# A change to a kernel

A Trainium2 kernel in raw Bass. Each change is traced through the code before it is run; then its result is given, and at the end why.

## The inputs

From the reference program:

~~~python
kernel_name = 'mk_adaln_attn_ffn_d1_seqx_r4_480c71'
~~~

The reference program's inputs, by name, type and shape:

~~~text
x: float32 [32, 64, 256]
cond_256: float32 [32, 64]
L0_cond_rms_w: float32 [256]
L0_cond_wg_W: float32 [256, 8]
L0_cond_wg_b: float32 [8]
L0_cond_gg_W: float32 [64, 8]
L0_cond_gg_b: float32 [8]
L0_cond_W1: float32 [8, 256, 512]
L0_cond_b1: float32 [8, 512]
L0_cond_W2: float32 [8, 512, 512]
L0_cond_b2: float32 [8, 512]
L0_cond_W3: float32 [8, 512, 256]
L0_cond_b3: float32 [8, 256]
L0_attn_Wv: float32 [256, 256]
L0_attn_bv: float32 [256]
L0_attn_Wo: float32 [256, 256]
L0_attn_bo: float32 [256]
L0_cond2_Wq: float32 [256, 256]
L0_cond2_Wk: float32 [256, 256]
L0_cond2_Wv: float32 [256, 256]
L0_cond2_Wo: float32 [256, 256]
L0_cond2_g1w: float32 [256, 64]
L0_cond2_g1b: float32 [256]
L0_cond2_b1w: float32 [256, 64]
L0_cond2_b1b: float32 [256]
L0_cond2_g2w: float32 [256, 64]
L0_cond2_g2b: float32 [256]
L0_cond2_b2w: float32 [256, 64]
L0_cond2_b2b: float32 [256]
L0_cond2_gate_w: float32 [1024, 256]
L0_cond2_hid_w: float32 [1024, 256]
L0_cond2_out_w: float32 [256, 1024]
L0_ffn_slot_query: float32 [1, 16, 256]
L0_ffn_d_Wq: float32 [256, 256]
L0_ffn_d_Wk: float32 [256, 256]
L0_ffn_d_Wv: float32 [256, 256]
L0_ffn_d_Wo: float32 [256, 256]
L0_ffn_d_bq: float32 [256]
L0_ffn_d_bk: float32 [256]
L0_ffn_d_bv: float32 [256]
L0_ffn_d_bo: float32 [256]
L0_ffn_c_Wq: float32 [256, 256]
L0_ffn_c_Wk: float32 [256, 256]
L0_ffn_c_Wv: float32 [256, 256]
L0_ffn_c_Wo: float32 [256, 256]
L0_ffn_c_bq: float32 [256]
L0_ffn_c_bk: float32 [256]
L0_ffn_c_bv: float32 [256]
L0_ffn_c_bo: float32 [256]
L0_ffn_e_ln_g: float32 [16, 256]
L0_ffn_e_ln_b: float32 [16, 256]
L0_ffn_e_W1: float32 [16, 256, 1024]
L0_ffn_e_b1: float32 [16, 1024]
L0_ffn_e_Wg: float32 [16, 256, 1024]
L0_ffn_e_bg: float32 [16, 1024]
L0_ffn_e_W2: float32 [16, 1024, 256]
L0_ffn_e_b2: float32 [16, 256]
~~~

## The kernel

This version passes the check below. Parts that the changes do not touch are left out, as marked.

~~~python
from contextlib import ExitStack
import numpy as np
import concourse.bass as bass
from concourse import mybir
ALU = mybir.AluOpType
ACT = mybir.ActivationFunctionType
F32 = mybir.dt.float32
F32R = mybir.dt.float32r
BF16 = mybir.dt.bfloat16
U32 = mybir.dt.uint32
I32 = mybir.dt.int32
AX_X = mybir.AxisListType.X
P = 128
NB, S, D = 32, 64, 256
T = NB * S
TT = T // P
KD = D // P
DC = 64
E1, M1 = 8, 512
KM = M1 // P
SLOT = 256
NT = (2 * T + E1 * (SLOT - 1)) // SLOT
# ... lines 23 to 25 left out
NH, DH = 16, 16
HC = P // DH
FH = 1024
NS = 16
EPS = 1e-6
LN_EPS = 1e-5
SCALE = float(DH) ** -0.5
PB = 2 * P
NBODY = T // PB
W_V1, W_O1, W_Q2, W_K2, W_V2, W_DQ, W_DK, W_DV, W_DO, W_CQ, W_CK, W_CV, W_CO = range(13)
ROW_BV1, ROW_BO1, ROW_DBO, ROW_CBO = range(4)
COL_BV1, COL_DBQ, COL_DBK, COL_DBV, COL_CBQ, COL_CBK, COL_CBV = range(7)
class Env:
    pass
def scope(nc, ctx, tag):
    def sb(name, shape, dt=F32):
        return ctx.enter_context(nc.sbuf_tensor(f"{tag}_{name}", shape, dt))
    def ps(name, shape, dt=F32):
        return ctx.enter_context(nc.psum_tensor(f"{tag}_{name}", shape, dt))
    sems = []
    def sem(name):
        sems.append(nc.alloc_semaphore(name=f"{tag}_{name}"))
        return sems[-1]
    @ctx.callback
    def _():
        if sems:
            nc.clear_and_free_semaphores(sems)
            nc.all_engine_barrier()
    return sb, ps, sem
def bc(ap, axis, n):
    shape = list(ap.shape)
    return ap.unsqueeze(axis).to_broadcast(shape[:axis] + [n] + shape[axis:])
def mm3(nc, out, ah, al, bh, bl, start, stop):
    nc.tensor.matmul(out, ah, bh, start=start, stop=False)
    nc.tensor.matmul(out, al, bh, start=False, stop=False)
    return nc.tensor.matmul(out, ah, bl, start=False, stop=stop)
def f32(ap):
    return ap.bitcast(F32)
# ... lines 64 to 67 left out
        sb, ps, sem = scope(nc, ctx, "route")
# ... lines 69 to 74 left out
        xT = sb("xT", [P, KD, T])
        sq = [w.raw[1][0][:, t * D:(t + 1) * D] for t in range(4)] + [w.raw[1][1][:, t * D:(t + 1) * D] for t in range(8)] + [w.raw[1][2][:, t * D:(t + 1) * D] for t in range(4)]
        ss = sb("ss", [P, TT])
# ... lines 78 to 83 left out
        oh = sb("oh", [P, 2, TT, E1])
# ... lines 85 to 105 left out
        pC = ps("pC", [P, TT, E1])
        pL = ps("pL", [P, 512])
        pR = ps("pR", [P, TT, E1])
        pS = ps("pS", [P, TT, E1])
# ... lines 110 to 123 left out
        block = ctx.enter_context(nc.Block())
# ... lines 125 to 140 left out
        def _(pool):
            pool.dma_start(g.tri[:, :], dr.tri).then_inc(const_in, 16)
            pool.dma_start(g.rev[:, :], dr.rev).then_inc(const_in, 16)
            pool.dma_start(g.headmask[:, :], dr.headmask).then_inc(const_in, 16)
            pool.wait_ge(small_in, 16 * 7)
            pool.dma_start(w.hi[0][1][:, :], dr.w[1][0]).then_inc(w.w2h_in[0], 16)
# ... lines 147 to 308 left out
    sb, _, sem = scope(nc, ctx, "moew")
# ... lines 310 to 319 left out
def experts(nc, g, dr):
    with g.moe_scope, ExitStack() as ctx:
        sb, ps, sem = scope(nc, ctx, "moe")
        w = g.moe_weights
        raw_w, wh, wl = w.raw, w.hi, w.lo
        raw_in, w2h_in, wh_ok, wl_ok = w.raw_in, w.w2h_in, w.hi_ok, w.lo_ok
# ... lines 326 to 333 left out
        ys = [sb(f"ysb{a}", [P, 2, D]) for a in range(2)]
        pX = ps("pX", [P, KD, SLOT])
# ... lines 336 to 346 left out
        block = ctx.enter_context(nc.Block())
# ... lines 348 to 373 left out
            def store(j):
                pool.wait_ge(y_ok, j + 1)
                pool.dma_start(ys_v[j], ys[j % 2][:, :, :]).then_inc(y_out[j % 2], 16)
# ... lines 377 to 496 left out
        def _(dve):
            v = nc.vector
            def weight_low(j, l, part=None):
# ... lines 500 to 506 left out
                else:
                    dve.wait_ge(wh_ok[l], j + 1)
                v.tensor_tensor(wl[a][l][:, n], raw_w[a][l][:, n], f32(wh[a][l][:, n]), ALU.subtract).then_inc(wl_ok[l], 1)
            def x_low(j):
                dve.wait_ge(xh_ok, j + 1)
                v.tensor_tensor(xl[:, :, :], pX[:, :, :], f32(xh[:, :, :]), ALU.subtract).then_inc(xl_ok, 1)
            def hidden_low(j, l, i):
                dve.wait_ge(hh_ok[l], 2 * j + i + 1)
                s = slice(2 * i, 2 * i + 2)
                v.tensor_tensor(hl[l][:, s, :], ht[l][:, s, :], f32(hh[l][:, s, :]), ALU.subtract).then_inc(hl_ok[l], 1)
            def result(j):
# ... lines 518 to 522 left out
                v.tensor_tensor(ys[a][:, :, :], pY[:, :, :], bc(b3[a][:, :], 1, 2), ALU.add).then_inc(y_ok, 1)
# ... lines 524 to 527 left out
            x_low(0)
            for j in range(NT):
                if j > 0:
                    weight_low(j, 1, 1)
                if j > 0:
                    hidden_low(j - 1, 1, 1)
                hidden_low(j, 0, 0)
                hidden_low(j, 0, 1)
                if j + 1 < NT:
                    x_low(j + 1)
                if j > 0:
                    result(j - 1)
                if j + 1 < NT:
                    weight_low(j + 1, 0)
                    weight_low(j + 1, 1, 0)
                    weight_low(j + 1, 2)
# ... lines 544 to 551 stand in the diff
        n_dve = KX_DVE[0 if first else 1]
        NK = KD if first else 1
        wh = [sb(f"wh{n}", [P, KD, D], F32R) for n in range(nw)]
        wl = [sb(f"wl{n}", [P, KD, D], F32R) for n in range(nw)]
        if first:
            rch = [sb(f"rch{a}", [P, 8, 2]) for a in range(2)]
            otm = [sb(f"otm{a}", [P, 8, 2, DH]) for a in range(2)]
            gat = [[sb(f"gat{c}{a}", [P, D]) for a in range(2)] for c in range(2)]
            ya = [[sb(f"ya{c}{a}", [P, D]) for a in range(2)] for c in range(2)]
        else:
            woh = sb("woh", [P, 4, D], F32R)
            wol = sb("wol", [P, 4, D], F32R)
            oh = sb("oh", [P, 4, 2, S], F32R)
            ol = sb("ol", [P, 4, 2, S], F32R)
            junk = [sb(f"junk{a}", [P, D]) for a in range(2)]
            u1 = sb("u1", [P, KD, PB])
            u2 = sb("u2", [P, KD, PB])
        yt = [sb(f"yt{a}", [P, D]) for a in range(2)]
        ih = sb("ih", [P, KD, 4, 2, S], F32R)
        il = sb("il", [P, KD, 4, 2, S], F32R)
        qT = None if first else sb("qT", [P, KD, PB])
        kT = sb("kT", [P, KD, PB])
        kx = sb("kx", [P, KD, HC, PB])
        vst = [sb(f"vst{a}", [P, 8, 2, 2, DH]) for a in range(2)]
        mx = [sb(f"mx{c}", [P, HC]) for c in range(2)]
        sm = [sb(f"sm{c}", [P, HC]) for c in range(2)]
        rc = None if first else [sb(f"rc{c}", [P, HC]) for c in range(2)]
        df = [sb(f"df{c}", [P, HC, S]) for c in range(2)]
        ex = [sb(f"ex{c}", [P, HC, S]) for c in range(2)]
        pn = None if first else [sb(f"pn{c}", [P, HC, S]) for c in range(2)]
        pt = [sb(f"pt{c}", [P, 4, P]) for c in range(2)]
        b0 = ps("b0", [P, 512])
        b1 = ps("b1", [P, 512])
        b2 = ps("b2", [P, 512])
        pS = [ps(f"pS{c}", [P, HC, S]) for c in range(2)]
        pT = [ps(f"pT{c}", [P, 4, P]) for c in range(2)]
        pV = ps("pV", [P, 512])
        pVf = pV[:, :].rearrange("p (j b s) -> p j b s", j=4, b=2)
        pVt = pV[:, :].rearrange("p (j b n) -> p j b n", j=8, b=2)
        wh_ok, wl_ok, vz_ok = sem("wh_ok"), sem("wl_ok"), sem("vz_ok")
        gat_in = [[sem(f"gat_in{c}{a}") for a in range(2)] for c in range(2)]
        ya_ok, yt_ok, x_ps, u1_ok, u2_ok, ih_ok, il_ok = (sem(n) for n in ("ya_ok", "yt_ok", "x_ps", "u1_ok", "u2_ok", "ih_ok", "il_ok"))
        q_ps, k_ps, v_ps, q_sb, k_sb, kx_dve, kx_act, v_sb = (sem(n) for n in ("q_ps", "k_ps", "v_ps", "q_sb", "k_sb", "kx_dve", "kx_act", "v_sb"))
        s_ps, mx_ok, df_ok, ex_ok, sm_ok, rc_ok, pn_ok = (sem(n) for n in ("s_ps", "mx_ok", "df_ok", "ex_ok", "sm_ok", "rc_ok", "pn_ok"))
        pt_ps, pt_sb, pv_ps, oh_ok, ol_ok, o_ps, o_sb, ot_ok, sq_ok = (sem(n) for n in ("pt_ps", "pt_sb", "pv_ps", "oh_ok", "ol_ok", "o_ps", "o_sb", "ot_ok", "sq_ok"))
        ff_in = sem("ff_in")
        o_out = [sem(f"o_out{a}") for a in range(2)]
        block = ctx.enter_context(nc.Block())
# ... lines 600 to 612 left out
        if first:
            @block.sync
            def _(sp):
                def store(i, a):
                    sp.wait_ge(ot_ok, 2 * (2 * i + a) + 2)
                    for b in range(2):
                        sp.dma_start(dr.heads[bass.ds(4 * i + 2 * a + b, 1)].rearrange("o h q d -> (o q) h d"),
                                     otm[a][b * S:(b + 1) * S, :, :, :].rearrange("p j s d -> p (j s) d")).then_inc(o_out[a], 16)
# ... lines 621 to 641 left out
            def combine(i):
                for a in range(2):
                    t = 2 * i + a
                    pool.wait_ge(ya_ok, 2 * t + 2)
                    after(pool, x_ps, i)
                    nc.gpsimd.tensor_tensor(yt[a][:, :], ya[0][a][:, :], ya[1][a][:, :], ALU.add).then_inc(yt_ok, 1)
# ... lines 648 to 658 left out
            def body(i):
                if not closing(i):
                    biased(i + 1)
                softmax_end(2 * i)
                softmax_end(2 * i + 1)
# ... lines 664 to 834 left out
            def exps(t, c):
                act.wait_ge(df_ok, 2 * t + c + 1)
                after(act, pt_ps if first else pn_ok, 2 * t + c - 1)
                nc.scalar.activation(ex[c][:, :, :], df[c][:, :, :], ACT.Exp, scale=SCALE).then_inc(ex_ok, 1)
# ... lines 839 to 849 left out
            def weights(t):
                for c in range(2):
                    act.wait_ge(pt_ps, 2 * t + c + 1)
                    after(act, pv_ps, t)
                    nc.scalar.activation(pt[c][:, :, :], pT[c][:, :, :], ACT.Copy).then_inc(pt_sb, 1)
# ... lines 855 to 910 left out
        def _(dve):
# ... lines 912 to 923 left out
            def low(i):
                src = (b0[:, :] if first else u2[:, :, :].rearrange("p k n -> p (k n)")).rearrange("p (k b s) -> p k b s", k=KD, b=4)
                dve.wait_ge(ih_ok, KD * (i + 1))
                for k in range(KD):
                    last = v.tensor_tensor(il[:, k, :, :, :], bc(src[:, k, :, :], 2, 2), f32(ih[:, k, :, :, :]), ALU.subtract)
                    last.then_inc(il_ok, 1)
# ... lines 930 to 954 left out
            def sums(t, a):
                for c in range(2):
# ... lines 957 to 961 left out
                    if first:
                        after(dve, ot_ok, 2 * t - 2)
                        v.reciprocal(rch[a][:, 4 * c:4 * c + 4, :], sm[c][:, :].rearrange("p (j s) -> p j s", s=2)).then_inc(rc_ok, 1)
                    else:
                        after(dve, pn_ok, n - 1)
                        v.reciprocal(rc[c][:, :], sm[c][:, :]).then_inc(rc_ok, 1)
            def results(t, a):
                if first:
                    dve.wait_ge(pv_ps, t + 1)
                    dve.wait_ge(rc_ok, 2 * t + 2)
                    if not (isinstance(t, int) and t < 2):
                        dve.wait_ge(o_out[a], 16 * (t - a))
                    for b in range(2):
                        r = slice(b * S, (b + 1) * S)
                        v.tensor_tensor(otm[a][r, :, :, :], pVt[r, :, b, :].rearrange("p j (s d) -> p j s d", s=2),
                                        bc(rch[a][r, :, :], 3, DH), ALU.mult).then_inc(ot_ok, 1)
                    return
                dve.wait_ge(oh_ok, 2 * t + 2)
                for b in range(2):
                    v.scalar_tensor_tensor(ol[:, :, b, :], pVf[:, :, b, :], g.batchmask[:, b:b + 1], f32(oh[:, :, b, :]),
                                           ALU.mult, ALU.subtract).then_inc(ol_ok, 1)
            def output(t):
                if first:
                    return
                dve.wait_ge(o_ps, t + 1)
                r = res[:, bass.ds(t, 1), :].rearrange("p o n -> p (o n)")
                v.tensor_tensor(out[:, bass.ds(t, 1), :].rearrange("p o n -> p (o n)"), b2[:, 0:D], r, ALU.add).then_inc(o_sb, 1)
            def body(i):
# ... lines 990 to 992 left out
                values(i, 0)
                if not opening(i):
                    output(2 * i - 2)
                softmax(2 * i)
# ... lines 997 to 999 left out
                if not opening(i):
                    results(2 * i - 1, 1)
                values(i, 1)
                if not closing(i):
                    low(i + 1)
                softmax(2 * i + 1)
                if not opening(i):
                    output(2 * i - 1)
                sums(2 * i + 1, 1)
            weight_low(0)
            if not first:
                weight_low(1)
                adapt(0)
            low(0)
            if not first:
                weight_low(2)
                weight_low(3)
            dve.wait_ge(vz_ok, 2)
            bodies(dve, body)
            results(TT - 2, 0)
            output(TT - 2)
# ... lines 1021 to 1169 stand in the diff
    with ExitStack() as ctx:
        sb, ps, sem = scope(nc, ctx, "ffn")
        wh = [sb(f"wh{n}", [P, KD * FH], F32R) for n in range(3)]
        wl = [sb(f"wl{n}", [P, KD * FH], F32R) for n in range(3)]
        ms = sb("ms", [P, TT])
        rv = sb("rv", [P, TT])
        inv = sb("inv", [P, TT])
        yt = [sb(f"yt{a}", [P, D]) for a in range(2)]
        u1 = sb("u1", [P, KD, 4, S])
        u2 = sb("u2", [P, KD, 4, S])
        ih = [sb(f"ih{a}", [P, KD, PB], F32R) for a in range(2)]
        il = [sb(f"il{a}", [P, KD, PB], F32R) for a in range(2)]
        sg = [sb(f"sg{r}", [P, 2, PB]) for r in range(2)]
        hf = [sb(f"hf{r}", [P, 2, PB]) for r in range(2)]
        hh = [sb(f"hh{r}", [P, 2, PB], F32R) for r in range(2)]
        hl = [sb(f"hl{r}", [P, 2, PB], F32R) for r in range(2)]
        pX = ps("pX", [P, KD, PB])
        pG = [ps(f"pG{r}", [P, 2, PB]) for r in range(2)]
        pH = [ps(f"pH{r}", [P, 2, PB]) for r in range(2)]
        pO = ps("pO", [P, 2, D])
        wh_ok, wl_ok, ms_ok, rv_ok, inv_ok, yt_ok, x_ps, u1_ok, u2_ok, ih_ok, il_ok = (
            sem(n) for n in ("wh_ok", "wl_ok", "ms_ok", "rv_ok", "inv_ok", "yt_ok", "x_ps", "u1_ok", "u2_ok", "ih_ok", "il_ok"))
        g_ps, h_ps, sg_ok, hf_ok, hh_ok, hl_ok, op_ps, o_sb = (
            sem(n) for n in ("g_ps", "h_ps", "sg_ok", "hf_ok", "hh_ok", "hl_ok", "op_ps", "o_sb"))
        block = ctx.enter_context(nc.Block())
        def after(eng, semaphore, value):
            if not (isinstance(value, int) and value <= 0):
                eng.wait_ge(semaphore, value)
        def pairs(eng, body):
# ... lines 1199 to 1208 left out
        def _(pe):
            w_h = [wh[n][:, :].rearrange("p (k m) -> p k m", k=KF if n == 2 else KD) for n in range(3)]
            w_l = [wl[n][:, :].rearrange("p (k m) -> p k m", k=KF if n == 2 else KD) for n in range(3)]
            def turn(i):
                pe.wait_ge(yt_ok, 2 * i + 2)
# ... lines 1214 to 1217 left out
                last.then_inc(x_ps, 1)
            def pair(i, j, a):
# ... lines 1220 to 1223 left out
                for w, bank, left, done in ((0, pG, sg_ok, g_ps), (1, pH, hf_ok, h_ps)):
                    if isinstance(i, int) and i == 0 and j < 2:
                        pe.wait_ge(wh_ok, w + 1)
# ... lines 1227 to 1319 left out
            def low(i, a):
                dve.wait_ge(ih_ok, i + 1)
                v.tensor_tensor(il[a][:, :, :], u2[:, :, :, :].rearrange("p k b s -> p k (b s)"), f32(ih[a][:, :, :]), ALU.subtract).then_inc(il_ok, 1)
# ... lines 1323 to 1331 left out
            def result(i):
                dve.wait_ge(op_ps, MP * i + MP)
                x2 = g.x[:, bass.ds(2 * i, 2), :]
                v.tensor_tensor(x2, pO[:, :, :], x2, ALU.add).then_inc(o_sb, 1)
# ... lines 1336 to 1358 left out
HS = HC * NS
# ... lines 1360 to 1368 left out
        sb, ps, sem = scope(nc, ctx, "slots")
        raw = [g.w_small[:, w] for w in (W_DK, W_CQ, W_DV)]
        wh = [sb(f"wh{n}", [P, KD, D], F32R) for n in range(3)]
        wl = [sb(f"wl{n}", [P, KD, D], F32R) for n in range(3)]
# ... lines 1373 to 1378 left out
        kT = sb("kT", [P, KD, PB])
        qT = sb("qT", [P, KD, PB])
        vt = sb("vt", [P, 2, D])
        mx = sb("mx", [P, KD, 4])
        df = sb("df", [P, KD, 4, S])
        ex = sb("ex", [P, KD, 4, S])
        sm = sb("sm", [P, KD, 4])
        rc = sb("rc", [P, KD, 4])
        pn = sb("pn", [P, KD, 4, S])
        pt = sb("pt", [P, KD, 2, HS])
        own = [sb(f"own{b}", [P, 4, NS, HC]) for b in range(2)]
        pX = ps("pX", [P, KD, PB])
# ... lines 1391 to 1393 left out
        pS = ps("pS", [P, KD, 4, S])
        pT = ps("pT", [P, KD, 2, HS])
        pU = [ps(f"pU{b}", [P, 2, KD, HC, NS]) for b in range(2)]
        wh_ok, wl_ok, sl_in, sq_ps, sq_ok, sx_ok = (sem(n) for n in ("wh_ok", "wl_ok", "sl_in", "sq_ps", "sq_ok", "sx_ok"))
        x_in, x_ps, xh_ok, xl_ok, k_ps, k_sb, q_ps, q_sb, q_out, v_ps, v_sb = (
            sem(n) for n in ("x_in", "x_ps", "xh_ok", "xl_ok", "k_ps", "k_sb", "q_ps", "q_sb", "q_out", "v_ps", "v_sb"))
        s_ps, mx_ok, df_ok, ex_ok, sm_ok, rc_ok, pn_ok, pt_ps, pt_sb, u_ps, own_ok, ot_ok = (
            sem(n) for n in ("s_ps", "mx_ok", "df_ok", "ex_ok", "sm_ok", "rc_ok", "pn_ok", "pt_ps", "pt_sb", "u_ps", "own_ok", "ot_ok"))
        block = ctx.enter_context(nc.Block())
# ... lines 1403 to 1415 left out
            def load(i):
                after(sp, x_ps, i)
                sp.dma_start(xt[:, :, :], g.x[:, bass.ds(2 * i, 2), :]).then_inc(x_in, 16)
            def store(i):
                sp.wait_ge(q_sb, KD * (i + 1))
                sp.dma_start(dr.q[bass.ds(i, 1)].rearrange("o p k n -> p (o k) n"), qT[:, :, :]).then_inc(q_out, 16)
# ... lines 1422 to 1439 left out
            def turn(i):
                pe.wait_ge(x_in, 16 * (i + 1))
                for a in range(2):
                    for k in range(KD):
                        last = nc.tensor.transpose(pX[:, k, a * P:(a + 1) * P], xt[:, a, k * P:(k + 1) * P], g.ident[:, :])
                last.then_inc(x_ps, 1)
# ... lines 1446 to 1520 left out
            def values(i):
                act.wait_ge(v_ps, i + 1)
                after(act, u_ps, i)
                nc.scalar.activation(vt[:, :, :], pVt[:, :, :], ACT.Copy).then_inc(v_sb, 1)
            def weights(i):
                act.wait_ge(pt_ps, i + 1)
                after(act, u_ps, i)
                nc.scalar.activation(pt[:, :, :, :], pT[:, :, :, :], ACT.Copy).then_inc(pt_sb, 1)
# ... lines 1529 to 1558 left out
            def low(i):
                dve.wait_ge(xh_ok, i + 1)
                v.tensor_tensor(xl[:, :, :], pX[:, :, :], f32(xh[:, :, :]), ALU.subtract).then_inc(xl_ok, 1)
# ... lines 1562 to 1595 left out
NG = NB // HC
def slot_norm(nc, g, dr):
    with ExitStack() as ctx:
        sb, ps, sem = scope(nc, ctx, "norm")
# ... lines 1600 to 1606 left out
        ss = sb("ss", [P, NG])
        ms = sb("ms", [P, NG])
        rv = sb("rv", [P, NG])
        inv = sb("inv", [P, NG])
        pO = [ps(f"pO{n}", [P, 2, D]) for n in range(NG // 2)]
        pR = [ps(f"pR{c}", [P, NG, P]) for c in range(KD)]
# ... lines 1613 to 1617 left out
        block = ctx.enter_context(nc.Block())
# ... lines 1619 to 1621 left out
        def _(sp):
            load_up(sp, g, dr, NS - 1, g.extra, g.extra_up)
            load_down(sp, g, dr, NS - 1, g.extra, g.extra_down)
# ... lines 1625 to 1687 left out
        sb, ps, sem = scope(nc, ctx, "sexp")
# ... lines 1689 to 1693 left out
        pA = [ps(f"pA{a}", [P, 512]) for a in range(2)]
        pT = [ps(f"pT{a}", [P, 4, 4, NB]) for a in range(2)]
        pY = [ps(f"pY{a}", [P, 512]) for a in range(2)]
        pR = [ps(f"pR{a}", [P, 512]) for a in range(2)]
        hs_ok, a_ps, uc_ok, t_ps, ub_ok, us_ok, uf_ok, y_ps, yc_ok, r_ps, o_ok = (
            sem(n) for n in ("hs_ok", "a_ps", "uc_ok", "t_ps", "ub_ok", "us_ok", "uf_ok", "y_ps", "yc_ok", "r_ps", "o_ok"))
        block = ctx.enter_context(nc.Block())
# ... lines 1701 to 1713 left out
        def weights(n, j):
            if isinstance(n, int) and n == 0:
                return g.extra, g.extra_up, g.extra_down, 16
            r = (j - 1) % NRING
            return g.ring[r], g.up_in[r], g.down_in[r], (n - 1 - r) * (16 // NRING) + 16
# ... lines 1719 to 1805 left out
            def result(n, j):
                dve.wait_ge(r_ps, n + 1)
                v.tensor_tensor(g.o2T[:, :, bass.ds(expert(n), 1), :].rearrange("p k o b -> p k (o b)"),
                                pR[j % 2][:, 0:KD * NB].rearrange("p (k b) -> p k b", k=KD),
                                g.baseT[:, :, bass.ds(expert(n), 1), :].rearrange("p k o b -> p k (o b)"), ALU.add).then_inc(o_ok, 1)
# ... lines 1811 to 1828 left out
        sb, ps, sem = scope(nc, ctx, "tok")
# ... lines 1830 to 1832 left out
        kx = sb("kx", [P, KD, 4, HC, NS])
        vx = sb("vx", [P, KD, 4, HC, NS])
        vo = sb("vo", [P, 4, KD, D])
        mx = sb("mx", [P, 2, KD, HC])
        df = sb("df", [P, 2, KD, HC, NS])
        ex = sb("ex", [P, 2, KD, HC, NS])
        sm = sb("sm", [P, 2, KD, HC])
        rc = sb("rc", [P, 2, KD, HC])
        pn = sb("pn", [P, 2, KD, HC, NS])
        pt = sb("pt", [P, 2, KD, P])
        xb = sb("xb", [P, 2, D])
        ot = [sb(f"ot{a}", [P, 2, D]) for a in range(2)]
        pVo = [ps(f"pVo{b}", [P, KD, D]) for b in range(4)]
        pS = ps("pS", [P, 2, KD, HC, NS])
        pT = ps("pT", [P, 2, KD, P])
        pO = [ps(f"pO{a}", [P, 2, D]) for a in range(2)]
        kv_ps, kv_sb, kx_ok, vx_ok, vo_ps, vo_sb = (sem(n) for n in ("kv_ps", "kv_sb", "kx_ok", "vx_ok", "vo_ps", "vo_sb"))
        s_ps, mx_ok, df_ok, ex_ok, sm_ok, rc_ok, pn_ok, pt_ps, pt_sb, o_ps, xb_ok, ot_ok = (
            sem(n) for n in ("s_ps", "mx_ok", "df_ok", "ex_ok", "sm_ok", "rc_ok", "pn_ok", "pt_ps", "pt_sb", "o_ps", "xb_ok", "ot_ok"))
        q_in = [sem(f"q_in{a}") for a in range(2)]
        o_out = [sem(f"o_out{a}") for a in range(2)]
        block = ctx.enter_context(nc.Block())
# ... lines 1855 to 1871 left out
            def load(i, a):
                after(sp, s_ps, i - 1)
                sp.dma_start(qt[a][:, :, :], dr.q[bass.ds(i, 1)].rearrange("o p k n -> p (o k) n")).then_inc(q_in[a], 16)
# ... lines 1875 to 1879 left out
            def body(i, a):
                after(pool, ot_ok, i)
                nc.gpsimd.tensor_tensor(xb[:, :, :], g.x1[:, bass.ds(2 * i, 2), :], bc(g.rows[:, ROW_CBO, :], 1, 2), ALU.add).then_inc(xb_ok, 1)
# ... lines 1883 to 1945 left out
            def weights(i):
                act.wait_ge(pt_ps, i + 1)
                after(act, o_ps, i)
                nc.scalar.activation(pt[:, :, :, :], pT[:, :, :, :], ACT.Copy).then_inc(pt_sb, 1)
            def values(i):
                for b in range(2):
                    act.wait_ge(vo_ps, 4 * i + b + 1)
                    after(act, o_ps, i)
                    nc.scalar.activation(vo[:, b, :, :], pVo[b][:, :, :], ACT.Copy).then_inc(vo_sb, 1)
            def store(i, a):
                act.wait_ge(ot_ok, i + 1)
                act.dma_start(dr.out[:, bass.ds(2 * i, 2), :], ot[a][:, :, :]).then_inc(o_out[a], 16)
# ... lines 1958 to 1974 left out
            def masked(i, to, source, done, used, per_body):
                after(dve, used, per_body * i)
                for c in range(KD):
                    v.tensor_tensor(to[:, c, :, :, :], bc(source[:, c, bass.ds(4 * i, 4), :], 2, HC), mask, ALU.mult).then_inc(done, 1)
# ... lines 1979 to 2004 left out
            def result(i, a):
                dve.wait_ge(o_ps, i + 1)
                dve.wait_ge(xb_ok, i + 1)
                if not (isinstance(i, int) and i < 2):
                    dve.wait_ge(o_out[a], 8 * (i - a))
                v.tensor_tensor(ot[a][:, :, :], pO[a][:, :, :], xb[:, :, :], ALU.add).then_inc(ot_ok, 1)
# ... lines 2011 to 2016 left out
    ident = np.eye(P, dtype=np.float32)
# ... lines 2018 to 2022 left out
    headmask = (p[:, None] // DH == np.arange(HC)[None, :]).astype(np.float32)
# ... lines 2024 to 2053 left out
    cols = [a["L0_attn_bv"], a[f + "d_bq"], a[f + "d_bk"], a[f + "d_bv"], a[f + "c_bq"], a[f + "c_bk"], a[f + "c_bv"]]
# ... lines 2055 to 2066 left out
        sb, ps, sem = scope(nc, ctx, "k")
        g = Env()
        g.x = sb("x", [P, TT, D])
        g.x1 = sb("x1", [P, TT, D])
        g.ident = sb("ident", [P, P])
        g.tri = sb("tri", [P, 2 * P])
        g.rev = sb("rev", [P, P])
        g.headmask = sb("headmask", [P, HC])
        g.batchmask = sb("batchmask", [P, 2])
        g.slot = [sb(f"slot{c}", [P, TT], U32) for c in range(2)]
        g.weight = [sb(f"weight{c}", [P, TT]) for c in range(2)]
        g.tile_expert = sb("tile_expert", [P, NT], I32)
        g.w_small = sb("w_small", [P, 13, KD, D])
        g.w_o1 = g.w_small[:, W_O1]
        g.wo4 = sb("wo4", [P, 4, D])
        g.rows = sb("rows", [P, 4, D])
        g.cols = sb("cols", [P, 7, KD])
        g.ada = sb("ada", [P, 4, KD, NB])
        g.inv1 = sb("inv1", [P, TT])
        route(nc, g, dr)
        experts(nc, g, dr)
        g.w_ff = sb("w_ff", [P, 3, KD * FH])
# ... lines 2089 to 2119 left out
    arrays, dr = {}, Env()
# ... lines 2121 to 2123 left out
        dr.__dict__[n] = nc.dram_tensor("in_" + n, v.shape, mybir.dt.from_np(v.dtype), kind="ExternalInput").ap()
    dr.w = [dr.w0, dr.w1, dr.w2]
    dr.xs = nc.dram_tensor("rows_of_experts", (NT * SLOT, D), F32, kind="Internal").ap()
    dr.ys = nc.dram_tensor("results_of_experts", (NT * SLOT, D), F32, kind="Internal").ap()
    dr.heads = nc.dram_tensor("results_of_heads", (NB, NH, S, DH), F32, kind="Internal").ap()
    dr.q = nc.dram_tensor("queries_of_tokens", (NBODY, P, KD, PB), F32, kind="Internal").ap()
    dr.out = nc.dram_tensor("out", (P, TT, D), F32, kind="ExternalOutput").ap()
# ... lines 2131 to 2133 left out
~~~

## The check

Each version is built for the chip and then run in the instruction-level simulator with its race detector on. The run must end, and the outputs must be finite and agree with the reference within bounds. A version can fail by a data race, a semaphore race, a deadlock, NaN or inf, wrong values, a read of memory that it has not written, or a refusal by the build. The simulator fills memory that was never written with NaN and refuses most reads of bytes that still belong to an earlier tile. The race detector takes semaphore waits and drains, with what follows from them, as order. Queue order serves between TensorE's matmuls and transposes, except in the row-tile case below; on another engine it does not order a compute instruction's write after an earlier compute instruction's read, whatever the distance. It also counts as data races, when nothing orders them, two engines on one PSUM bank and 32-partition quadrant, reads included; two matmuls from different row tiles of one tiling mode into one bank and quadrant; and two Pool instructions in which different Q7 cores both read or both write the same 16 partitions, the cores being counted from each operand's start partition. A wait on an engine's compute instruction covers its earlier compute instructions. Most reads of SBUF or PSUM bytes last written under another tensor's name are refused, padding included.

## Change 1, to the kernel above

~~~diff
--- before.py
+++ after.py
@@ -544,8 +544,395 @@
                 hidden_low(j, 1, 0)
             hidden_low(NT - 1, 1, 1)
             result(NT - 1)
+HD1 = DH + 1
+HR = 4
+def s_slot(j):
+    r, c, u = j // 4, j // 2 % 2, j % 2
+    return 4 * c + 2 * r + u
+def scores_of(nc, pS, q, kx, tok0, tokk):
+    last = None
+    for c in range(KD):
+        for r in range(2):
+            rows = slice(64 * r, 64 * r + 64)
+            for b in range(2):
+                last = nc.tensor.matmul(pS[b * S:(b + 1) * S, 8 * r + HR * c:8 * r + HR * c + HR, :],
+                                        q[rows, c, tok0 + b * S:tok0 + (b + 1) * S],
+                                        kx[rows, c, :, tokk + b * S:tokk + (b + 1) * S], start=True, stop=True)
+    return last
+def values_of(nc, bank, xT, w):
+    last = None
+    for b in range(4):
+        for k in range(KD):
+            for u in range(2):
+                last = nc.tensor.matmul(bank[u * S:(u + 1) * S, b, :, :], xT[:, k, b * S:(b + 1) * S],
+                                        w[:, k, :].rearrange("p (j s d) -> p j s d", j=8, s=2)[:, :, u, :], start=k == 0, stop=k == KD - 1)
+    return last
+def results_of(nc, bank, pt, vst, b0):
+    last = None
+    for j in range(8):
+        p = s_slot(j)
+        for b in range(2):
+            last = nc.tensor.matmul(bank[b * S:(b + 1) * S, 2 * p:2 * p + 2, :].rearrange("p s d -> p (s d)"), pt[:, j, b * S:(b + 1) * S],
+                                    vst[:, b0 + b, p, :, :].rearrange("p s d -> p (s d)"), start=True, stop=True)
+    return last
+def attention_first(nc, g, dr):
+    with ExitStack() as ctx:
+        sb, ps, sem = scope(nc, ctx, "attn1")
+        LAG = 2
+        gat = [[sb(f"gat{c}{a}", [P, D]) for a in range(2)] for c in range(2)]
+        ya = [sb(f"ya{a}", [P, D]) for a in range(2)]
+        yt = [sb(f"yt{a}", [P, D]) for a in range(2)]
+        xT = sb("xT", [P, KD, PB])
+        kT = sb("kT", [P, KD, PB])
+        kx = sb("kx", [P, KD, HR, PB])
+        m4 = sb("m4", [P, HR])
+        vst = [sb(f"vst{a}", [P, 4, 8, 2, HD1]) for a in range(2)]
+        mx = [sb(f"mx{a}", [P, NH]) for a in range(2)]
+        df = [sb(f"df{a}", [P, NH, S]) for a in range(2)]
+        ex = [sb(f"ex{a}", [P, NH, S]) for a in range(2)]
+        pt = sb("pt", [P, 8, P])
+        rc = [sb(f"rc{a}", [P, NH]) for a in range(2)]
+        otm = [sb(f"otm{a}", [P, NH, DH]) for a in range(2)]
+        rows = [sb(f"rows{a}", [P, 2, D]) for a in range(2)]
+        rT = sb("rT", [P, KD, PB])
+        xb = [sb(f"xb{a}", [P, 2, D]) for a in range(2)]
+        junk = [sb(f"junk{a}", [P, D]) for a in range(2)]
+        ss = sb("ss", [P, TT])
+        ms = sb("ms", [P, TT])
+        rv = sb("rv", [P, TT])
+        condT = sb("condT", [DC, NB])
+        adaw = sb("adaw", [DC, 4, D])
+        adab = sb("adab", [P, 4, KD])
+        pS = [ps(f"pS{a}", [P, NH, S]) for a in range(2)]
+        pA, pB, pC, pD = (ps(n, [P, 512]) for n in ("pA", "pB", "pC", "pD"))
+        four = lambda bank: bank[:, :].rearrange("p (j n) -> p j n", j=4)
+        two = lambda bank: bank[:, :].rearrange("p (k n) -> p k n", k=2)
+        pV = pC[:, :].rearrange("p (b j d) -> p b j d", b=4, j=8)
+        pR = pA[:, 0:NH * HD1].rearrange("p (h d) -> p h d", h=NH)
+        gat_in = [[sem(f"gat_in{c}{a}") for a in range(2)] for c in range(2)]
+        ya_ok, yt_ok, x_ps, xT_sb, k_ps, k_sb, kx_dve, kx_pool, m4_ok = (
+            sem(n) for n in ("ya_ok", "yt_ok", "x_ps", "xT_sb", "k_ps", "k_sb", "kx_dve", "kx_pool", "m4_ok"))
+        v_ps, v_sb, vz_ok, s_ps, mx_ok, df_ok, ex_ok, pt_ps, pt_sb = (
+            sem(n) for n in ("v_ps", "v_sb", "vz_ok", "s_ps", "mx_ok", "df_ok", "ex_ok", "pt_ps", "pt_sb"))
+        r_ps, rc_ok, ot_ok, rt_ps, rT_sb, o_ps, o_sb, xb_ok, sq_ok = (
+            sem(n) for n in ("r_ps", "rc_ok", "ot_ok", "rt_ps", "rT_sb", "o_ps", "o_sb", "xb_ok", "sq_ok"))
+        ada_in, ada_ps, ada_sb, ms_ok, rv_ok, inv_ok, ff_in = (
+            sem(n) for n in ("ada_in", "ada_ps", "ada_sb", "ms_ok", "rv_ok", "inv_ok", "ff_in"))
+        o_out = [sem(f"o_out{a}") for a in range(2)]
+        rows_in = [sem(f"rows_in{a}") for a in range(2)]
+        block = ctx.enter_context(nc.Block())
+        heads = dr.heads.rearrange("(n b) h (i l) d -> n (b h i) (l d)", b=4, l=S // 4)
+        @block.sync
+        def _(sp):
+            def store(t):
+                sp.wait_ge(ot_ok, t + 1)
+                for b in range(2):
+                    sp.dma_start(dr.heads[2 * t + b:2 * t + b + 1].rearrange("o h q d -> (o q) h d"),
+                                 otm[t % 2][b * S:(b + 1) * S, :, :]).then_inc(o_out[t % 2], 16)
+            def load(i):
+                for a in range(2):
+                    sp.wait_ge(o_out[a], 32 * (i + 1))
+                if i >= 2:
+                    sp.wait_ge(rt_ps, i - 1)
+                sp.dma_start(rows[i % 2][:, :, :], heads[i:i + 1].rearrange("o (s p) c -> p (o s) c", p=P)).then_inc(rows_in[i % 2], 16)
+            sp.dma_start(condT[:, :], dr.condT).then_inc(ada_in, 16)
+            sp.dma_start(adaw[:, :, :], dr.adaw).then_inc(ada_in, 16)
+            sp.dma_start(adab[:, :, :], dr.adab).then_inc(ada_in, 16)
+            for t in range(TT):
+                store(t)
+                if t == 0:
+                    sp.dma_start(g.w_ff[:, :, :], dr.w_ff).then_inc(ff_in, 16)
+                if t % 2 == 0 and t >= 2:
+                    load(t // 2 - 1)
+            load(NBODY - 1)
+            sp.wait_ge(ff_in, 16)
+        @block.gpsimd
+        def _(pool):
+            def gather(i):
+                for a in range(2):
+                    t = 2 * i + a
+                    for c in range(2):
+                        if i > 0:
+                            pool.wait_ge(yt_ok, t - 1)
+                            pool.wait_ge(ya_ok, t - 1)
+                        nc.gpsimd.indirect_dma_start(
+                            out=gat[c][a][:, :], out_offset=None, in_=dr.ys,
+                            in_offset=bass.IndirectOffsetOnAxis(ap=g.slot[c][:, t:t + 1], axis=0)).then_inc(gat_in[c][a], 16)
+            def residual(i):
+                if i >= 2:
+                    pool.wait_ge(o_sb, i - 1)
+                nc.gpsimd.tensor_tensor(xb[i % 2][:, :, :], g.x[:, 2 * i:2 * i + 2, :], bc(g.rows[:, ROW_BO1, :], 1, 2), ALU.add).then_inc(xb_ok, 1)
+            def masked(i):
+                pool.wait_ge(m4_ok, 1)
+                pool.wait_ge(k_sb, 2 * (i + 1))
+                nc.gpsimd.tensor_scalar(kx[:, :, HR - 1, :], kT[:, :, :], m4[:, HR - 1:HR], None, ALU.mult).then_inc(kx_pool, 1)
+            gather(0)
+            for a in range(2):
+                nc.gpsimd.memset(vst[a][:, :, :, :, :], 0.0).then_inc(vz_ok, 1)
+            pool.wait_ge(vz_ok, 2)
+            for a in range(2):
+                for u in range(2):
+                    nc.gpsimd.memset(vst[a][u * S:(u + 1) * S, :, :, u, DH:HD1], 1.0).then_inc(vz_ok, 1)
+            pool.wait_ge(vz_ok, 6)
+            gather(1)
+            masked(0)
+            for i in range(NBODY):
+                if i + 1 < NBODY:
+                    masked(i + 1)
+                if i + 2 < NBODY:
+                    gather(i + 2)
+                if i > 0:
+                    residual(i - 1)
+            residual(NBODY - 1)
+        @block.tensor
+        def _(pe):
+            def turn(i):
+                pe.wait_ge(yt_ok, 2 * i + 2)
+                if i > 0:
+                    pe.wait_ge(v_sb, 2 * i)
+                for a in range(2):
+                    for k in range(KD):
+                        last = nc.tensor.transpose(two(pC)[:, k, a * P:(a + 1) * P], yt[a][:, k * P:(k + 1) * P], g.ident[:, :])
+                last.then_inc(x_ps, 1)
+            def keys(i):
+                pe.wait_ge(xT_sb, i + 1)
+                if i - 1 - LAG >= 0:
+                    pe.wait_ge(o_sb, i - LAG)
+                for m in range(KD):
+                    for k in range(KD):
+                        last = nc.tensor.matmul(two(pD)[:, m, :], g.w_small[:, W_V1, k, m * P:(m + 1) * P], xT[:, k, :], start=k == 0, stop=k == KD - 1)
+                last.then_inc(k_ps, 1)
+            def values(i):
+                pe.wait_ge(xT_sb, i + 1)
+                values_of(nc, pV, xT, g.w_small[:, W_V1]).then_inc(v_ps, 1)
+            def scores(t):
+                i = t // 2
+                pe.wait_ge(k_sb, 2 * (i + 1))
+                pe.wait_ge(kx_dve, (HR - 1) * (i + 1))
+                pe.wait_ge(kx_pool, i + 1)
+                if t >= 2:
+                    pe.wait_ge(df_ok, t - 1)
+                scores_of(nc, pS[t % 2], kT, kx, t % 2 * P, t % 2 * P).then_inc(s_ps, 1)
+            def turn_weights(t):
+                pe.wait_ge(ex_ok, t + 1)
+                for n, bank in enumerate((pA, pB)):
+                    if n == 0 and t > 0:
+                        pe.wait_ge(ot_ok, t)
+                    if n == 1 and t % 2 == 1 and t // 2 >= LAG:
+                        pe.wait_ge(rT_sb, t // 2 - LAG + 1)
+                    for j in range(4):
+                        last = nc.tensor.transpose(four(bank)[:, j, :], ex[t % 2][:, 8 * n + 2 * j:8 * n + 2 * j + 2, :].rearrange("p h k -> p (h k)"), g.ident[:, :])
+                    last.then_inc(pt_ps, 1)
+            def results(t):
+                pe.wait_ge(pt_sb, 2 * t + 2)
+                pe.wait_ge(v_sb, 2 * (t // 2 + 1))
+                results_of(nc, pR, pt, vst[t // 2 % 2], t % 2 * 2).then_inc(r_ps, 1)
+            def turn_rows(i):
+                pe.wait_ge(rows_in[i % 2], 16 * (i // 2 + 1))
+                for s in range(2):
+                    for k in range(KD):
+                        last = nc.tensor.transpose(two(pB)[:, k, s * P:(s + 1) * P], rows[i % 2][:, s, k * P:(k + 1) * P], g.ident[:, :])
+                last.then_inc(rt_ps, 1)
+            def product(i):
+                pe.wait_ge(rT_sb, i + 1)
+                if i + LAG + 1 < NBODY:
+                    pe.wait_ge(k_sb, 2 * (i + LAG + 2))
+                if i > 0:
+                    pe.wait_ge(o_sb, i)
+                for s in range(2):
+                    for k in range(KD):
+                        last = nc.tensor.matmul(two(pD)[:, s, :], rT[:, k, s * P:(s + 1) * P], g.w_o1[:, k, :], start=k == 0, stop=k == KD - 1)
+                last.then_inc(o_ps, 1)
+            turn(0)
+            pe.wait_ge(ada_in, 48)
+            pa = pB[:, 0:4 * KD * NB].rearrange("p (n k b) -> p n k b", n=4, k=KD)
+            for n in range(4):
+                for k in range(KD):
+                    last = nc.tensor.matmul(pa[:, n, k, :], adaw[:, n, k * P:(k + 1) * P], condT[:, :], start=True, stop=True)
+            last.then_inc(ada_ps, 1)
+            keys(0)
+            values(0)
+            turn(1)
+            scores(0)
+            pe.wait_ge(ada_sb, 1)
+            for i in range(NBODY):
+                t = 2 * i
+                scores(t + 1)
+                if i + 1 < NBODY:
+                    keys(i + 1)
+                turn_weights(t)
+                if i + 1 < NBODY:
+                    values(i + 1)
+                results(t)
+                if i >= LAG:
+                    turn_rows(i - LAG)
+                if i + 1 < NBODY:
+                    scores(t + 2)
+                turn_weights(t + 1)
+                if i >= LAG:
+                    product(i - LAG)
+                results(t + 1)
+                if i + 2 < NBODY:
+                    turn(i + 2)
+            for i in range(NBODY - LAG, NBODY):
+                turn_rows(i)
+                product(i)
+        @block.scalar
+        def _(act):
+            def weighted(i):
+                for a in range(2):
+                    t = 2 * i + a
+                    if i > 0:
+                        act.wait_ge(yt_ok, t - 1)
+                    act.wait_ge(gat_in[0][a], 16 * (i + 1))
+                    nc.scalar.activation(ya[a][:, :], gat[0][a][:, :], ACT.Copy, scale=g.weight[0][:, t:t + 1]).then_inc(ya_ok, 1)
+            def tokens_turned(i):
+                act.wait_ge(x_ps, i + 1)
+                if i > 0:
+                    act.wait_ge(v_ps, i)
+                nc.scalar.activation(xT[:, :, :], two(pC), ACT.Copy).then_inc(xT_sb, 1)
+            def keys(i):
+                act.wait_ge(k_ps, i + 1)
+                if i > 0:
+                    act.wait_ge(s_ps, 2 * i)
+                    act.wait_ge(kx_dve, (HR - 1) * i)
+                    act.wait_ge(kx_pool, i)
+                for m in range(KD):
+                    nc.scalar.activation(kT[:, m, :], two(pD)[:, m, :], ACT.Identity, bias=g.cols[:, COL_BV1, m:m + 1]).then_inc(k_sb, 1)
+            def weights(t):
+                for n, bank in enumerate((pA, pB)):
+                    act.wait_ge(pt_ps, 2 * t + n + 1)
+                    if t > 0:
+                        act.wait_ge(r_ps, t)
+                    nc.scalar.activation(pt[:, 4 * n:4 * n + 4, :], four(bank), ACT.Copy).then_inc(pt_sb, 1)
+            def exps(t):
+                act.wait_ge(df_ok, t + 1)
+                if t >= 2:
+                    act.wait_ge(pt_ps, 2 * (t - 1))
+                nc.scalar.activation(ex[t % 2][:, :, :], df[t % 2][:, :, :], ACT.Exp, scale=SCALE).then_inc(ex_ok, 1)
+            def rows_turned(i):
+                act.wait_ge(rt_ps, i + 1)
+                if i > 0:
+                    act.wait_ge(o_ps, i)
+                nc.scalar.activation(rT[:, :, :], two(pB), ACT.Copy).then_inc(rT_sb, 1)
+            def squares(i):
+                act.wait_ge(o_sb, i + 1)
+                for s in range(2):
+                    t = 2 * i + s
+                    if i > 0:
+                        act.wait_ge(sq_ok, t - 1)
+                    nc.scalar.activation(junk[s][:, :], g.x1[:, t, :], ACT.Square, accum_out=ss[:, t:t + 1]).then_inc(sq_ok, 1)
+            weighted(0)
+            tokens_turned(0)
+            keys(0)
+            weighted(1)
+            tokens_turned(1)
+            exps(0)
+            for i in range(NBODY):
+                t = 2 * i
+                if i + 1 < NBODY:
+                    keys(i + 1)
+                weights(t)
+                exps(t + 1)
+                if i >= LAG:
+                    rows_turned(i - LAG)
+                weights(t + 1)
+                if i + 2 < NBODY:
+                    weighted(i + 2)
+                if i + 1 < NBODY:
+                    exps(t + 2)
+                if i + 2 < NBODY:
+                    tokens_turned(i + 2)
+                if i > LAG:
+                    squares(i - LAG - 1)
+            for i in range(NBODY - LAG, NBODY):
+                rows_turned(i)
+                squares(i - 1)
+            squares(NBODY - 1)
+            act.wait_ge(rv_ok, 1)
+            nc.scalar.activation(g.inv1[:, :], rv[:, :], ACT.Sqrt).then_inc(inv_ok, 1)
+        @block.vector
+        def _(dve):
+            v = nc.vector
+            def combine(i):
+                for a in range(2):
+                    t = 2 * i + a
+                    dve.wait_ge(gat_in[1][a], 16 * (i + 1))
+                    dve.wait_ge(ya_ok, t + 1)
+                    if i > 0:
+                        dve.wait_ge(x_ps, i)
+                    v.scalar_tensor_tensor(yt[a][:, :], gat[1][a][:, :], g.weight[1][:, t:t + 1], ya[a][:, :], ALU.mult, ALU.add).then_inc(yt_ok, 1)
+            def masked(i):
+                dve.wait_ge(k_sb, 2 * (i + 1))
+                if i > 0:
+                    dve.wait_ge(s_ps, 2 * i)
+                for s in range(HR - 1):
+                    v.tensor_scalar(kx[:, :, s, :], kT[:, :, :], m4[:, s:s + 1], None, ALU.mult).then_inc(kx_dve, 1)
+            def values(i):
+                dve.wait_ge(v_ps, i + 1)
+                if i == 0:
+                    dve.wait_ge(vz_ok, 6)
+                if i >= 2:
+                    dve.wait_ge(r_ps, 2 * (i - 1))
+                for u in range(2):
+                    r = slice(u * S, (u + 1) * S)
+                    v.tensor_tensor(vst[i % 2][r, :, :, u, 0:DH], pV[r, :, :, :],
+                                    bc(g.rows[r, ROW_BV1, :].rearrange("p (j s d) -> p j s d", j=8, s=2)[:, :, u, :], 1, 4), ALU.add).then_inc(v_sb, 1)
+            def softmax(t):
+                a = t % 2
+                dve.wait_ge(s_ps, t + 1)
+                v.tensor_reduce(mx[a][:, :], pS[a][:, :, :], AX_X, ALU.max).then_inc(mx_ok, 1)
+                dve.wait_ge(mx_ok, t + 1)
+                if t >= 2:
+                    dve.wait_ge(ex_ok, t - 1)
+                v.tensor_tensor(df[a][:, :, :], pS[a][:, :, :], bc(mx[a][:, :], 2, S), ALU.subtract).then_inc(df_ok, 1)
+            def results(t):
+                a = t % 2
+                dve.wait_ge(r_ps, t + 1)
+                v.reciprocal(rc[a][:, :], pR[:, :, DH]).then_inc(rc_ok, 1)
+                dve.wait_ge(rc_ok, t + 1)
+                if t >= 2:
+                    dve.wait_ge(o_out[a], 32 * (t // 2))
+                v.tensor_tensor(otm[a][:, :, :], pR[:, :, 0:DH], bc(rc[a][:, :], 2, DH), ALU.mult).then_inc(ot_ok, 1)
+            def output(i):
+                dve.wait_ge(o_ps, i + 1)
+                dve.wait_ge(xb_ok, i + 1)
+                v.tensor_tensor(g.x1[:, 2 * i:2 * i + 2, :], two(pD), xb[i % 2][:, :, :], ALU.add).then_inc(o_sb, 1)
+            v.tensor_tensor(m4[:, :], g.headmask[:, 0:HR], g.headmask[:, HR:2 * HR], ALU.add).then_inc(m4_ok, 1)
+            dve.wait_ge(m4_ok, 1)
+            combine(0)
+            dve.wait_ge(ada_ps, 1)
+            dve.wait_ge(ada_in, 48)
+            v.tensor_tensor(g.ada[:, :, :, :], pB[:, 0:4 * KD * NB].rearrange("p (n k b) -> p n k b", n=4, k=KD), bc(adab[:, :, :], 3, NB), ALU.add).then_inc(ada_sb, 1)
+            combine(1)
+            masked(0)
+            values(0)
+            softmax(0)
+            for i in range(NBODY):
+                t = 2 * i
+                softmax(t + 1)
+                if i + 1 < NBODY:
+                    masked(i + 1)
+                results(t)
+                if i + 1 < NBODY:
+                    values(i + 1)
+                    softmax(t + 2)
+                if i + 2 < NBODY:
+                    combine(i + 2)
+                if i >= LAG:
+                    output(i - LAG)
+                results(t + 1)
+            for i in range(NBODY - LAG, NBODY):
+                output(i)
+            dve.wait_ge(sq_ok, TT)
+            v.tensor_scalar(ms[:, :], ss[:, :], 1.0 / D, EPS, ALU.mult, ALU.add).then_inc(ms_ok, 1)
+            dve.wait_ge(ms_ok, 1)
+            v.reciprocal(rv[:, :], ms[:, :]).then_inc(rv_ok, 1)
 KX_DVE = (4, 4)
 def self_attention(nc, g, dr, first, w_raw, wo_raw, res, out, ssq):
+    if first:
+        attention_first(nc, g, dr)
+        return
     with ExitStack() as ctx:
         sb, ps, sem = scope(nc, ctx, "attn1" if first else "attn2")
         nw = len(w_raw)
@@ -1021,149 +1408,7 @@
             results(TT - 1, 1)
             output(TT - 1)
 def project_first(nc, g, dr):
-    with ExitStack() as ctx:
-        sb, ps, sem = scope(nc, ctx, "proj")
-        wh = sb("wh", [P, KD, D], F32R)
-        wl = sb("wl", [P, KD, D], F32R)
-        rows = [sb(f"rows{a}", [P, 2, D]) for a in range(2)]
-        oh = [sb(f"oh{a}", [P, KD, PB], F32R) for a in range(2)]
-        ol = [sb(f"ol{a}", [P, KD, PB], F32R) for a in range(2)]
-        xb = [sb(f"xb{a}", [P, 2, D]) for a in range(2)]
-        junk = [sb(f"junk{a}", [P, D]) for a in range(2)]
-        ss = sb("ss", [P, TT])
-        ms = sb("ms", [P, TT])
-        rv = sb("rv", [P, TT])
-        condT = sb("condT", [DC, NB])
-        adaw = sb("adaw", [DC, 4, D])
-        adab = sb("adab", [P, 4, KD])
-        pX = [ps(f"pX{a}", [P, KD, PB]) for a in range(2)]
-        pO = [ps(f"pO{a}", [P, 2, D]) for a in range(2)]
-        pA = ps("pA", [P, 4, KD, NB])
-        wh_ok, wl_ok, x_ps, oh_ok, ol_ok, xb_ok, o_ps, o_sb, sq_ok = (
-            sem(n) for n in ("wh_ok", "wl_ok", "x_ps", "oh_ok", "ol_ok", "xb_ok", "o_ps", "o_sb", "sq_ok"))
-        ada_in, ada_ps, ada_sb, ms_ok, rv_ok, inv_ok = (sem(n) for n in ("ada_in", "ada_ps", "ada_sb", "ms_ok", "rv_ok", "inv_ok"))
-        rows_in = [sem(f"rows_in{a}") for a in range(2)]
-        block = ctx.enter_context(nc.Block())
-        heads = dr.heads.rearrange("(n b) h (i l) d -> n (b h i) (l d)", b=4, l=S // 4)
-        def pairs(eng, body):
-            body(0, 0)
-            body(1, 1)
-            with eng.Fori(1, NBODY // 2) as p:
-                body(2 * p, 0)
-                body(2 * p + 1, 1)
-        def again(i):
-            return not (isinstance(i, int) and i < 2)
-        def tiles(t, i):
-            return t[:, bass.ds(2 * i, 2), :]
-        @block.sync
-        def _(sp):
-            sp.dma_start(condT[:, :], dr.condT).then_inc(ada_in, 16)
-            sp.dma_start(adaw[:, :, :], dr.adaw).then_inc(ada_in, 16)
-            sp.dma_start(adab[:, :, :], dr.adab).then_inc(ada_in, 16)
-            def body(i, a):
-                if again(i):
-                    sp.wait_ge(x_ps, i - 1)
-                sp.dma_start(rows[a][:, :, :], heads[bass.ds(i, 1)].rearrange("o (s p) c -> p (o s) c", p=P)).then_inc(rows_in[a], 16)
-            pairs(sp, body)
-        @block.gpsimd
-        def _(pool):
-            def body(i, a):
-                if again(i):
-                    pool.wait_ge(o_sb, i - 1)
-                nc.gpsimd.tensor_tensor(xb[a][:, :, :], tiles(g.x, i), bc(g.rows[:, ROW_BO1, :], 1, 2), ALU.add).then_inc(xb_ok, 1)
-            pairs(pool, body)
-        @block.tensor
-        def _(pe):
-            def turn(i, a):
-                pe.wait_ge(rows_in[a], 8 * (i - a) + 16)
-                if again(i):
-                    pe.wait_ge(oh_ok, i - 1)
-                    pe.wait_ge(ol_ok, i - 1)
-                for s in range(2):
-                    for k in range(KD):
-                        last = nc.tensor.transpose(pX[a][:, k, s * P:(s + 1) * P], rows[a][:, s, k * P:(k + 1) * P], g.ident[:, :])
-                last.then_inc(x_ps, 1)
-            def product(i, a):
-                pe.wait_ge(oh_ok, i + 1)
-                pe.wait_ge(ol_ok, i + 1)
-                if again(i):
-                    pe.wait_ge(o_sb, i - 1)
-                for s in range(2):
-                    for k in range(KD):
-                        last = mm3(nc, pO[a][:, s, :], oh[a][:, k, s * P:(s + 1) * P], ol[a][:, k, s * P:(s + 1) * P],
-                                   wh[:, k, :], wl[:, k, :], k == 0, k == KD - 1)
-                last.then_inc(o_ps, 1)
-            turn(0, 0)
-            pe.wait_ge(wh_ok, 1)
-            pe.wait_ge(wl_ok, 1)
-            turn(1, 1)
-            pe.wait_ge(ada_in, 48)
-            for n in range(4):
-                for k in range(KD):
-                    last = nc.tensor.matmul(pA[:, n, k, :], adaw[:, n, k * P:(k + 1) * P], condT[:, :], start=True, stop=True)
-            last.then_inc(ada_ps, 1)
-            product(0, 0)
-            with pe.Fori(1, NBODY // 2) as p:
-                turn(2 * p, 0)
-                product(2 * p - 1, 1)
-                turn(2 * p + 1, 1)
-                product(2 * p, 0)
-            product(NBODY - 1, 1)
-        @block.scalar
-        def _(act):
-            nc.scalar.activation(wh[:, :, :], g.w_o1, ACT.Copy).then_inc(wh_ok, 1)
-            def body(i, a):
-                act.wait_ge(x_ps, i + 1)
-                if again(i):
-                    act.wait_ge(o_ps, i - 1)
-                nc.scalar.activation(oh[a][:, :, :], pX[a][:, :, :], ACT.Copy).then_inc(oh_ok, 1)
-            def squares(i):
-                act.wait_ge(o_sb, i + 1)
-                for s in range(2):
-                    if not (isinstance(i, int) and i < 1):
-                        act.wait_ge(sq_ok, 2 * i + s - 1)
-                    nc.scalar.activation(junk[s][:, :], g.x1[:, bass.ds(2 * i + s, 1), :].rearrange("p o n -> p (o n)"), ACT.Square,
-                                         accum_out=ss[:, bass.ds(2 * i + s, 1)]).then_inc(sq_ok, 1)
-            for i in range(4):
-                body(i, i % 2)
-                if i >= 2:
-                    squares(i - 2)
-            with act.Fori(2, NBODY // 2) as p:
-                body(2 * p, 0)
-                squares(2 * p - 2)
-                body(2 * p + 1, 1)
-                squares(2 * p - 1)
-            squares(NBODY - 2)
-            squares(NBODY - 1)
-            act.wait_ge(rv_ok, 1)
-            nc.scalar.activation(g.inv1[:, :], rv[:, :], ACT.Sqrt).then_inc(inv_ok, 1)
-        @block.vector
-        def _(dve):
-            v = nc.vector
-            dve.wait_ge(wh_ok, 1)
-            v.tensor_tensor(wl[:, :, :], g.w_o1, f32(wh[:, :, :]), ALU.subtract).then_inc(wl_ok, 1)
-            def low(i, a):
-                dve.wait_ge(oh_ok, i + 1)
-                v.tensor_tensor(ol[a][:, :, :], pX[a][:, :, :], f32(oh[a][:, :, :]), ALU.subtract).then_inc(ol_ok, 1)
-            def result(i, a):
-                dve.wait_ge(o_ps, i + 1)
-                dve.wait_ge(xb_ok, i + 1)
-                v.tensor_tensor(tiles(g.x1, i), pO[a][:, :, :], xb[a][:, :, :], ALU.add).then_inc(o_sb, 1)
-            low(0, 0)
-            low(1, 1)
-            dve.wait_ge(ada_ps, 1)
-            v.tensor_tensor(g.ada[:, :, :, :], pA[:, :, :, :], bc(adab[:, :, :], 3, NB), ALU.add).then_inc(ada_sb, 1)
-            result(0, 0)
-            with dve.Fori(1, NBODY // 2) as p:
-                low(2 * p, 0)
-                result(2 * p - 1, 1)
-                low(2 * p + 1, 1)
-                result(2 * p, 0)
-            result(NBODY - 1, 1)
-            dve.wait_ge(sq_ok, TT)
-            v.tensor_scalar(ms[:, :], ss[:, :], 1.0 / D, EPS, ALU.mult, ALU.add).then_inc(ms_ok, 1)
-            dve.wait_ge(ms_ok, 1)
-            v.reciprocal(rv[:, :], ms[:, :]).then_inc(rv_ok, 1)
+    pass
 KF = FH // P
 MP = KF // 2
 def swiglu(nc, g, dr):
~~~

### Trace

1. Hunks in order.
 - Hunk 1a adds helpers `s_slot`, `scores_of`, `values_of`, `results_of`: head order, and matmul slices into pS, pC and pA.
 - Hunk 1b adds `attention_first`: its own SBUF tiles, pS (two, of two banks each), pA to pD (one bank each), new semaphores, and a software pipeline with `LAG = 2` over NBODY = 8 bodies and TT = 16 tiles.
 - Hunk 1c makes `self_attention` return early when `first`.
 - Hunk 2 empties `project_first`; its ada product, output product, squares and inv1 move into `attention_first`.

2. Head order and banks. `pS[b * S:(b + 1) * S, 8 * r + HR * c:...]`: pS is 16*64*4 = 4096 bytes, two banks. Row tile r=0 writes positions 0–7 (bank 0) and r=1 writes 8–15 (bank 1). Do two row tiles meet in one bank? No; the Trainium skill's PSUM page makes that collision a matter of bank and quadrant, and the banks differ. Position 8r+4c+s holds head 8c+4r+s; transpose index 4r+2c+u maps by `s_slot` to pair 4c+2r+u, which is the true pair. The banks total 4+4 = 8, which fits.

3. `values_of` alternates u inside k, so two accumulation groups are open in pC. They lie on partitions 0–63 and 64–127. The PSUM page clears bits only on the quadrants written, so neither `start` disturbs the other; b=1 starts after b=0 has finished. This closes.

4. Pool memsets. The zero fill covers 128 partitions; the ones fill at `u * S` = 64 counts its cores from 64. Could core 0 race core 4 on partitions 64–79? `pool.wait_ge(vz_ok, 2)` stands between, and `pool.wait_ge(vz_ok, 6)` follows. The four ones fills use matching cores on each half.

5. DRAM heads. Each tile stores two DMAs of 16 on `o_out[t % 2]`. `load(i)` waits 32*(i+1) on both after `store(2i+2)` is issued. Could that later store fill o_out[0] early? `ot_ok` for tile 2i+2 comes only after DVE waits `o_out[a], 32 * (t // 2)` = 32(i+1), so tile 2i has already landed. Rows slots: `rt_ps, i - 1` frees slot i%2. Both hold.

6. Prologue by hand. DVE combine(0) gives yt_ok 2; PE turn(0) gives x_ps 1; ada_ps becomes 1; ACT tokens_turned(0) gives xT_sb 1; PE keys(0) gives k_ps 1 and values(0) gives v_ps 1. ACT keys(0) gives k_sb 2, then weighted(1) gives ya_ok 4. DVE ada gives ada_sb 1, combine(1) gives yt_ok 4, masked(0) gives kx_dve 3, values(0) gives v_sb 2. PE turn(1) waits yt_ok 4 and v_sb 2, both reached. scores(0) needs k_sb 2, kx_dve 3 and kx_pool 1, all reached. pB holds ada until `pe.wait_ge(ada_sb, 1)`. The prologue runs through.

7. DVE write after read on rc: `v.reciprocal(rc[a]...)` at t=2 rewrites what the multiply of t=0 read. It waits r_ps 3; PE's results(2) follows turn_weights(2), which waits `ot_ok` 2, so the multiply of t=0 is done. For mx, s_ps t+1 follows `df_ok, t - 1`. Both are ordered by semaphores and not by the queue.

8. Bank pA: transposes, ACT copy, results, DVE read. results(t) waits `pt_sb, 2 * t + 2`, and the next transposes wait `ot_ok, t`. Bank pC: turn waits `v_sb, 2 * i`, values waits xT_sb. Neither leaves two engines on one bank.

9. Bank pD is shared by keys and product, with these waits.
 - In keys: `if i - 1 - LAG >= 0: pe.wait_ge(o_sb, i - LAG)`.
 - In product: `if i + LAG + 1 < NBODY: pe.wait_ge(k_sb, 2 * (i + LAG + 2))`.
 - The loop issues `keys(i + 1)` early in trip i and `product(i - LAG)` late in the same trip.

 Is the o_sb count already produced when keys asks for it?
 - Trip 0: keys(1) has 1-1-2 = -2, no wait. No product.
 - Trip 1: keys(2) has -1, no wait. i=1 is below LAG, no product.
 - Trip 2: scores(5) comes first, waiting k_sb 6, kx_dve 9, kx_pool 3 and df_ok 4; these come from keys(2), masked(2) and softmax(3), issued in trip 1 on their engines. Then keys(3): 3-1-2 = 0, so the guard holds and PE waits o_sb >= 3-2 = 1.

10. Who raises o_sb to 1? Only `output(i)` on DVE: `v.tensor_tensor(g.x1[...], two(pD), ...).then_inc(o_sb, 1)`, preceded by `dve.wait_ge(o_ps, i + 1)`. output(0) needs o_ps 1. o_ps is raised only by product. product(0) is issued in trip i=2, after keys(3), on the same PE queue. The tail loop's products are for bodies 6 and 7 and come later still. So PE stops at keys(3) on an increment that depends on an instruction behind it.

11. Could any other path release it? product(0) itself waits k_sb 2*(0+2+2) = 8, which is ACT keys(3), needing k_ps 4 from the very keys(3) that is stopped. The two waits point at each other, so no reordering of other engines helps. A middle trip, i=4: keys(5) asks o_sb 3, while only products 0 and 1 lie before it; the ask is one too many at each trip from 2 on, up to keys(7) asking 5 with four products before it.

12. Do the trips before that point fail otherwise? kT rewrite: ACT keys(i) waits `s_ps, 2 * i`, kx_dve and kx_pool. vst slot reuse waits `r_ps, 2 * (i - 1)`. gat reuse waits `yt_ok, t - 1` and `ya_ok, t - 1`. xT is rewritten after `v_ps, i`, which covers the earlier keys on PE. ex waits `pt_ps, 2 * (t - 1)`, df waits ex_ok, pt waits r_ps. All close. SBUF for the new scope is near 67 KiB, about what the replaced scope held; the global total cannot be formed.

13. Weighing: no race appears in trips 0 and 1, the operands look legal, and the only fault found is certain on every schedule. The forecast is a hang in trip 2, with PE at keys(3) on o_sb 1, DVE eventually at output(0) or before it for o_ps, and the rest waiting behind.

Verdict before the run: it deadlocks (chance of passing: 3 in 100).

### Result

The version deadlocked.

~~~text
DeadlockException: Deadlock detected!
simulate(): machine quiescent with 22 timeline(s) still parked — deadlock:
  Core 0: ACT waits for PE, PE waits for DVE, DVE waits for ACT.
  The program has branches, so an instruction said to be still to come may never run.
  Core 0: ACT is stuck at I-7197 (EventSemaphore, just before kernel.py:801): attn1_k_ps (Sem108) is 3 and must be >= 4. PE I-6422 (Matmult, kernel.py:703) would add 1, but comes 3 instructions after I-6419, where PE is stuck; 4 more instructions would add to it.
  Core 0: PE is stuck at I-6419 (Matmult, kernel.py:703): attn1_o_sb (Sem128) is 0 and must be >= 1. DVE I-7566 (TensorTensor, kernel.py:900) would add 1, but comes 18 instructions after I-7538, where DVE is stuck; 7 more instructions would add to it.
  Core 0: DVE is stuck at I-7538 (EventSemaphore, just before kernel.py:870): attn1_k_sb (Sem109) is 6 and must be >= 8. ACT I-7199 (Activation, kernel.py:801) would add 1, but comes 2 instructions after I-7197, where ACT is stuck; 9 more instructions would add to it.
~~~

## Trying a fix

Steps 9 to 11 found this fault: PE is stuck at keys(3) with o_sb 0, needing 1, ACT has k_ps 3 of 4, and DVE stands at masked(3) with k_sb 6 of 8. The repair must request only output i - 2 - LAG, whose product precedes keys(i).

~~~diff
--- before.py
+++ after.py
@@ -697,6 +697,6 @@
             def keys(i):
                 pe.wait_ge(xT_sb, i + 1)
-                if i - 1 - LAG >= 0:
-                    pe.wait_ge(o_sb, i - LAG)
+                if i - 1 - LAG > 0:
+                    pe.wait_ge(o_sb, i - 1 - LAG)
                 for m in range(KD):
                     for k in range(KD):
~~~

keys(3) no longer waits, and keys(4) to keys(7) wait for o_sb 1 to 4, each from a product of the trip before. That count still protects the last product in pD, and product's own k_sb wait protects the keys written between. No space or increment changes. The remaining risk is a race, a wrong value or a memory clash in trips 2 to 7 or the tail, which the hang hid. Chance of passing: 85 in 100.

The patched version passed the check.

The run confirms that the patched waits let the program end with accepted outputs and no race report; the patched version was not run on a chip. The patch cures the fault and gives up no overlap or part of the change. Moving `product` ahead of `keys` would not do alone: its `k_sb` wait and DVE's order, `masked(i + 1)` before `output(i - LAG)`, would have to change too.

## Why change 1 failed

An engine's wait holds back its own later instructions, so an awaited count must come from work that does not depend on them; this follows from the code. Before the change, `product` and its outputs had the banks `pO[a]` in `project_first`, apart from the attention scope, and asked only for the output two bodies back. The Trainium skill's page on debugging hangs counts an unsatisfiable set of semaphore waits as a hang, so a chip would hang too (not run).

The trace in hindsight. Steps 9 to 11 decided it.

Step 12 is right in "SBUF for the new scope is near 67 KiB": the printed tiles add up to 68,720 bytes per partition (vst 8,704 bytes, df and ex 16,384, kx 8,192, gat 4,096, the rest 31,344). Its "about what the replaced scope held" is loose: that scope's printed tiles come to about 58 KiB if `w_raw` holds one weight.

Step 13 is wrong that DVE stops "for o_ps": the message puts it before `output(0)`, at `masked(3)`, waiting for `k_sb`, which ACT's `keys(3)` must raise.

The pass of the patched version settles, for the checker, the doubts closed in steps 2 to 5, 7 and 8.

To carry over. When two stages of a software pipeline share a buffer, write out each engine's issue order for the first trip whose guard holds, and check that the awaited count does not depend, through any engine, on an instruction that stands behind the wait in its own engine's queue.
